# Gated linear recurrence block with layer norms and top-2 expert feed-forward

A Trainium2 kernel in raw Bass for eight cores, and a series of changes to it. Each change is traced through the code, then its result is given.

The kernel normalises 16 row tiles, transposes them, and runs 64 units of f, i and g projections on Tensor, with a gated scan on Vector and the sigmoids on Scalar. It then sums the squares of g into `pss`, projects the result through `wot`, scales it by `rms`, adds the residual in `xr` and normalises again for the router. Routing builds slot and block tables on Vector; gpsimd gathers rows, streams expert weights into `ring` and scatter-adds the expert outputs into `y`. PSUM tensors such as `po`, `pss` and `plog` pass from Tensor to Vector, and others to Scalar. Explicit counting semaphores such as `s_st`, `s_x2`, `s_lg` and `s_lc` order every hand-over between engines.

## The inputs

The reference program's inputs, by name, type and shape, before any split over the cores:

~~~text
L0_attn_hidden_states: float32 [8, 2048, 2048]
L0_attn_Wi: float32 [2048, 2048]
L0_attn_Wf: float32 [2048, 2048]
L0_attn_Wg: float32 [2048, 2048]
L0_attn_g_norm_weight: float32 [2048]
L0_attn_Wo: float32 [2048, 2048]
L0_ffn_router_w: float32 [8, 2048]
L0_ffn_w1: float32 [8, 2048, 1024]
L0_ffn_w2: float32 [8, 2048, 1024]
L0_ffn_w3: float32 [8, 1024, 2048]
~~~

## The kernel

This version passes the check below. Parts that the changes do not touch are left out, as marked.

~~~python
import numpy as np
import ml_dtypes
import itertools
from contextlib import ExitStack
import concourse.bass as bass
import concourse.mybir as mybir
from concourse.bass_utils import run_bass_kernel_spmd
F32 = mybir.dt.float32
BF16 = mybir.dt.bfloat16
AF = mybir.ActivationFunctionType
ALU = mybir.AluOpType
AX = mybir.AxisListType
I32 = mybir.dt.int32
U32 = mybir.dt.uint32
U8 = mybir.dt.uint8
RV = bass.RuntimeValue
L = 2048
DM = 2048
EM = 2048
FF = 1024
NEXP = 8
TL = 16
TD = 16
TEm = 16
EPS = 1e-5
NB = 39
PLACE = [4, 2, 0, 1, 3]
PAIR = 32768
UNIT = 128 * 8192
SKIP = UNIT
_CACHED = {}
UNITS = ([(m, c) for c in range(4) for m in range(4)]
         + [(m, c) for m in range(4, 12) for c in range(4)]
         + [(m, c) for c in range(4) for m in range(12, 16)])
LAST_USE = {m: max(n for n, u in enumerate(UNITS) if u[0] == m) for m in range(16)}
NU = len(UNITS)
class Tally:
    def __init__(self):
        self.n = 0
    def one(self):
        self.n += 1
        return 1
CF_J, CF_B, CF_E, CF_THR, CF_MASK, CF_M, CF_U, CF_P1, CF_PAD, CF_ONE = 0, 128, 168, 176, 191, 319, 351, 357, 358, 359
CF_N = 360
LK_S, LK_D1, LK_D2, LK_PE, LK_SRC, LK_BST, LK_NB, LK_E, LK_N = 0, 1, 2, 3, 4, 5, 6, 7, 8
TB_SRC, TB_N = 3, 9
def _const_bf():
    p = np.arange(128)
    upper = (p[:, None] < p[None, :]).astype(np.float32)
    return np.concatenate([upper, np.ones((128, 128), np.float32)], axis=1).astype(ml_dtypes.bfloat16)
def _const_f():
    c = np.zeros((128, CF_N), np.float32)
    c[:, CF_J:CF_J + 128] = np.arange(128)
    c[:, CF_B:CF_B + 40] = np.arange(40)
    c[:, CF_E:CF_E + 8] = np.arange(8)
    c[:, CF_THR:CF_THR + 15] = 128.0 * np.arange(1, 16)
    c[:, CF_MASK:CF_MASK + 128] = (np.arange(128) % 16 != 0)
    c[:, CF_M:CF_M + 32] = np.arange(32) % 16
    c[:, CF_U:CF_U + 6] = np.arange(6)
    c[:, CF_P1] = np.arange(128) + 1
    c[:, CF_ONE] = 1.0
    c[:, CF_PAD] = np.arange(128) + L + 1
    return c
def _const_look():
    e = np.arange(NEXP)
    t = np.zeros((1, LK_N, NEXP), np.float32)
    place = lambda i: np.array(PLACE)[(3 * e + i) % 5]
    t[0, LK_S] = place(0) * PAIR
    t[0, LK_D1] = place(3) * PAIR
    t[0, LK_D2] = place(4) * PAIR
    t[0, LK_PE] = place(0) + 8 * place(1) + 64 * place(2)
    t[0, LK_SRC] = 6.0 * np.minimum(e + 1, 7) * UNIT
    t[0, LK_E] = e
    return t.reshape(1, LK_N * NEXP)
def free_operands(eng, i, which):
    for o in list(i.ins.ins) + list(i.ins.outs):
        if isinstance(o, mybir.RegisterAccessPattern) and o.reg_ap_offset:
            eng.free_register(bass.RegisterHandle(o.reg_ap_offset, which))
def build():
    nc = bass.Bass("TRN2", target_bir_lowering=False)
    xin = nc.dram_tensor("x", [L, DM], F32, kind="ExternalInput").ap()
    wfig_d = nc.dram_tensor("wfig", [3 * TEm, 128, DM], F32, kind="ExternalInput").ap()
    wo_d = nc.dram_tensor("wo4", [4, 128, 4 * DM], F32, kind="ExternalInput").ap()
    gw_d = nc.dram_tensor("gwv", [128, TEm], F32, kind="ExternalInput").ap()
    rw_d = nc.dram_tensor("rw", [128, TD * NEXP], F32, kind="ExternalInput").ap()
    wffn_d = nc.dram_tensor("wffn", [6 * NEXP, 128, 8192], F32, kind="ExternalInput").ap()
    yout = nc.dram_tensor("y", [L + 128, DM], F32, kind="ExternalOutput").ap()
    ident_dram = nc.inline_tensor(np.eye(128, dtype=ml_dtypes.bfloat16), name="identc")
    xn2d = nc.dram_tensor("xn2d", [L, DM], BF16).ap()
    cbf_dram = nc.inline_tensor(_const_bf(), name="cbfc")
    cf_dram = nc.inline_tensor(_const_f(), name="cfc")
    clk_dram = nc.inline_tensor(_const_look(), name="clkc")
    with ExitStack() as ctx:
        sem = lambda name: ctx.enter_context(nc.semaphore(name))
        s_id = sem("ident_loaded")
        s_cs = sem("consts_loaded")
        s_gwt = sem("gw_loaded")
        s_rw = sem("router_loaded")
        s_yd = sem("pad_rows_set")
        s_x = [sem(f"x{i}") for i in range(4)]
        s_dv = sem("dve_chain")
        s_st = sem("ln1_stats")
        s_ap = sem("ln1_applied")
        s_tx1 = sem("xn_transposed")
        s_te0 = sem("xnT_low_ready")
        s_te1 = sem("xnT_high_ready")
        s_w = [sem(f"wtile{i}") for i in range(12)]
        s_f = sem("f_mm")
        s_i = sem("i_mm")
        s_g = sem("g_mm")
        s_sf = sem("f_sigmoid")
        s_si = sem("i_sigmoid")
        s_t1 = sem("i_silu")
        s_xi = sem("scan_input")
# ... lines 115 to 117 left out
        s_t2 = sem("o_silu")
        s_u = sem("u_ready")
        s_sq = sem("g_squared")
        s_acc = sem("g_squares_added")
        s_wo = [sem(f"wo{i}") for i in range(4)]
        s_ssq = sem("g_square_sums")
        s_xr = [sem(f"xr{i}") for i in range(3)]
        s_om = sem("o_mm")
        s_x2 = sem("x2_ready")
        s_xo = [sem(f"x2_stored{i}") for i in range(3)]
        s_st2 = sem("ln2_stats")
        s_ap2 = sem("ln2_applied")
        s_xd = [sem("xn2_stored0"), sem("xn2_stored1")]
        s_tx2 = sem("xn2_transposed")
        s_te2 = sem("xn2T_ready")
        s_lg = sem("logits_mm")
        s_lc = sem("logits_copied")
        s_rms = sem("sums_read")
        s_da = sem("da")
        s_wa = sem("wa")
        s_rt = sem("route_chain")
        s_m = sem("expert_masks")
        s_clk = sem("look_consts")
        s_pos = sem("positions")
        s_cnt = sem("counts")
        s_jv = sem("slot_onehots")
        s_tabm = sem("slot_tables_summed")
        s_idx = sem("slot_indices")
        s_tab = sem("block_tables")
        s_w0 = [sem(f"first_weights{i}") for i in range(5)]
# ... lines 148 to 155 left out
        s_sg = sem("gate_silu")
        s_h = sem("h_ready")
        s_th = sem("h_transposed")
        s_the = sem("hT_ready")
        s_ym = sem("y_mm")
        s_ya = sem("y_evicted_act")
        s_yv = sem("y_evicted_dve")
        sb = lambda n_, s_, d_: ctx.enter_context(nc.sbuf_tensor(n_, s_, d_))
        ident = sb("identsb", [128, 128], BF16)
        gwt = sb("gwt", [128, 16], F32)
        bnst = sb("bnst", [128, 24], F32)
        nw = sb("newton", [128, 64], F32)
        mv = sb("mv", [128, 2], F32)
        lnsc = sb("lnsc", [128, 32], F32)
        lnb = sb("lnb", [128, 32], F32)
        carry = sb("carry", [128, 16], F32)
        rms = sb("rms", [128, 16], F32)
        wab = sb("wab", [128, 32], F32)
        rwT = sb("rwT", [128, 128], BF16)
        logtm = sb("logtm", [128, 128], F32)
        top8s = sb("top8s", [128, 128], F32)
        idx8 = sb("idx8", [128, 128], U32)
        cbf = sb("cbf", [128, 256], BF16)
        cf = sb("cf", [128, CF_N], F32)
        idxg = sb("idxg", [128, 40], U32)
        idxs = sb("idxs", [128, 40], U32)
        wslot = sb("wslot", [128, 40], F32)
        tblk = sb("tblk", [1, 40 * TB_N], I32)
        tpk = sb("tpk", [1, 20], I32)
        with ExitStack() as st:
            sa = lambda n_, s_, d_: st.enter_context(nc.sbuf_tensor(n_, s_, d_))
# ... lines 187 to 195 left out
        with ExitStack() as st:
            sa = lambda n_, s_, d_: st.enter_context(nc.sbuf_tensor(n_, s_, d_))
            sa("padA", [128, 4 * 8192], BF16)
            xb, xn = [], []
            for i in range(4):
                sa(f"padA{i}", [128, 2048], BF16)
                xb.append(sa(f"xb{i}", [128, DM], F32))
                xn.append(sa(f"xn{i}", [128, DM], BF16))
        with ExitStack() as st:
            sa = lambda n_, s_, d_: st.enter_context(nc.sbuf_tensor(n_, s_, d_))
# ... lines 206 to 213 left out
        with ExitStack() as st:
            sa = lambda n_, s_, d_: st.enter_context(nc.sbuf_tensor(n_, s_, d_))
# ... lines 216 to 222 left out
        with ExitStack() as st:
            sa = lambda n_, s_, d_: st.enter_context(nc.sbuf_tensor(n_, s_, d_))
# ... lines 225 to 230 left out
        with ExitStack() as st:
            sa = lambda n_, s_, d_: st.enter_context(nc.sbuf_tensor(n_, s_, d_))
# ... lines 233 to 241 left out
        with ExitStack() as st:
            ps = lambda n_, s_, d_: st.enter_context(nc.psum_tensor(n_, s_, d_))
# ... lines 244 to 247 left out
        with ExitStack() as st:
            ps = lambda n_, s_, d_: st.enter_context(nc.psum_tensor(n_, s_, d_))
# ... lines 250 to 253 left out
        with ExitStack() as st:
            ps = lambda n_, s_, d_: st.enter_context(nc.psum_tensor(n_, s_, d_))
# ... lines 256 to 258 left out
        with ExitStack() as st:
            ps = lambda n_, s_, d_: st.enter_context(nc.psum_tensor(n_, s_, d_))
# ... lines 261 to 270 left out
        def _(q):
            q.dma_start(out=ident[:], in_=ident_dram.ap()).then_inc(s_id, 16)
            for t in range(TL):
                if t >= 4:
                    q.wait_ge(s_ap, t - 3)
                q.dma_start(out=xb[t % 4][:], in_=xin[t * 128:(t + 1) * 128, :]).then_inc(s_x[t % 4], 16)
                if t == 3:
                    q.dma_start(out=gwt[:], in_=gw_d).then_inc(s_gwt, 16)
            q.dma_start(out=cbf[:], in_=cbf_dram.ap()).then_inc(s_cs, 16)
            q.dma_start(out=cf[:], in_=cf_dram.ap()).then_inc(s_cs, 16)
            q.dma_start(out=yout[L:L + 128, :], in_=xin[0:128, :]).then_inc(s_yd, 16)
            q.wait_ge(s_g, NU)
            for t in range(2):
                q.dma_start(out=xr[t][:], in_=xin[t * 128:(t + 1) * 128, :]).then_inc(s_xr[t], 16)
            q.wait_ge(s_u, NU)
            q.wait_ge(s_acc, NU)
            q.dma_start(out=xr[2][:], in_=xin[256:384, :]).then_inc(s_xr[2], 16)
            for t in range(TL):
                q.wait_ge(s_x2, 4 * t + 4)
                q.dma_start(out=yout[t * 128:(t + 1) * 128, :], in_=xr[t % 3][:]).then_inc(s_xo[t % 3], 16)
                q.wait_ge(s_ap2, t + 1)
                q.dma_start(out=xn2d[t * 128:(t + 1) * 128, :], in_=xn2[t % 2][:]).then_inc(s_xd[t % 2], 16)
                if t + 3 < TL:
                    q.wait_ge(s_xo[t % 3], 16 * (t // 3 + 1))
                    q.dma_start(out=xr[t % 3][:], in_=xin[(t + 3) * 128:(t + 4) * 128, :]).then_inc(s_xr[t % 3], 16)
            q.wait_ge(s_tabm, 1)
            q.dma_start(out=look[:], in_=clk_dram.ap()).then_inc(s_clk, 16)
            q.wait_ge(s_yd, 16)
        @block.gpsimd
        def _(q):
            for j in range(3 * TEm):
                if j >= 12:
                    m, w = divmod(j - 12, 3)
                    q.wait_ge((s_f, s_i, s_g)[w], LAST_USE[m] + 1)
                q.dma_start(out=wtile(j), in_=wfig_d[j]).then_inc(s_w[j % 12], 16)
                if j == 2:
                    q.dma_start(out=rwT[:], in_=rw_d).then_inc(s_rw, 16)
            for c in range(4):
                q.wait_ge(s_g, 52 + 4 * c)
                q.dma_start(out=wot[:, c * 8192:(c + 1) * 8192], in_=wo_d[c]).then_inc(s_wo[c], 16)
            def unit_load(n, s):
                slot = 2 * PLACE[n // 2] + n % 2
                q.dma_start(out=ring[:, slot * 16384:(slot + 1) * 16384].bitcast(BF16),
                            in_=wffn_d[n]).then_inc(s, 16)
            unit_load(0, s_w0[0])
            unit_load(1, s_w0[0])
            q.wait_ge(s_om, 32)
            unit_load(2, s_w0[1])
            unit_load(3, s_w0[1])
            q.wait_ge(s_om, 64)
            unit_load(4, s_w0[2])
            unit_load(5, s_w0[2])
            unit_load(6, s_w0[3])
            def gather(b):
                q.indirect_dma_start(out=xg[b % 2][:], out_offset=None, in_=xn2d,
                                     in_offset=bass.IndirectOffsetOnAxis(ap=idxg[:, b:b + 1], axis=0)
                                     ).then_inc(s_xg[b % 2], 16)
            def scatter(b):
                q.wait_ge(s_ya, 2 * b + 2)
                q.wait_ge(s_yv, 2 * b + 2)
                if b >= 1:
                    q.wait_ge(s_sc[(b - 1) % 2], 16 * ((b - 1) // 2 + 1))
                q.indirect_dma_start(out=yout, out_offset=bass.IndirectOffsetOnAxis(ap=idxs[:, b:b + 1], axis=0),
                                     in_=yb[b % 2][:], in_offset=None,
                                     compute_op=ALU.add).then_inc(s_sc[b % 2], 16)
            src_flat = wffn_d.rearrange("u p c -> (u p c)")
            def ring_load(b, u, dcol, half, s):
# ... lines 338 to 341 left out
                if half:
                    q.reg_alu(rd, rd, half * 16384, ALU.add)
                vs = RV.of_register_unchecked(rs, min_val=0, max_val=47 * UNIT)
                vd = RV.of_register_unchecked(rd, min_val=0, max_val=5 * PAIR - 16384,
# ... lines 346 to 384 left out
        def _(pe):
            def tr1(t):
                pe.wait_ge(s_ap, t + 1)
                for h in range(2):
                    if t >= 1:
                        pe.wait_ge((s_te0, s_te1)[h], t)
                    for k in range(8):
                        i = pe.transpose(out=pt1[h][:, k * 128:(k + 1) * 128],
                                         in_=xn[t % 2][:, h * 1024 + k * 128:h * 1024 + (k + 1) * 128],
                                         identity=ident[:])
                    i.then_inc(s_tx1, 1)
            def proj(pt, j, c):
                for k in range(TD):
                    i = pe.matmul(out=pt[:], lhsT=wtile(j)[:, k * 128:(k + 1) * 128], rhs=xnT4[:, c, k, :],
                                  start=(k == 0), stop=(k == TD - 1))
                return i
# ... lines 401 to 403 left out
            for n, (m, c) in enumerate(UNITS):
# ... lines 405 to 416 left out
                proj(pi[n % 2], 3 * m + 1, c).then_inc(s_i, 1)
                if n + 4 < TL:
                    tr1(n + 4)
                if c == 0:
                    pe.wait_ge(s_w[(3 * m + 2) % 12], 16 * (3 * m // 12 + 1))
                if n >= 2:
                    pe.wait_ge(s_sq, n - 1)
                    pe.wait_ge(s_u, n - 1)
                proj(pg[n % 2], 3 * m + 2, c).then_inc(s_g, 1)
            def sums(t0, t1):
                for t in range(t0, t1):
                    i = pe.matmul(out=pss[:, t:t + 1], lhsT=acc[:, t * 128:(t + 1) * 128],
                                  rhs=cf[:, CF_ONE:CF_ONE + 1], start=True, stop=True)
                i.then_inc(s_ssq, 1)
            def oproj(t, q4, es):
                for e in es:
                    i = pe.matmul(out=po[q4][:], lhsT=u_at(e, t // 4)[:, t % 4 * 128:(t % 4 + 1) * 128],
                                  rhs=wot[:, e * 2048 + q4 * 512:e * 2048 + (q4 + 1) * 512],
                                  start=(e == 0), stop=(e == 15))
                return i
            def tr2(t):
                pe.wait_ge(s_ap2, t + 1)
                for h in range(2):
                    if t >= 1:
                        pe.wait_ge(s_te2, 2 * t - 1 + h)
                    for k in range(8):
                        i = pe.transpose(out=pt2[h][:, k * 128:(k + 1) * 128],
                                         in_=xn2[t % 2][:, h * 1024 + k * 128:h * 1024 + (k + 1) * 128],
                                         identity=ident[:])
                    i.then_inc(s_tx2, 1)
            def logits(t):
                pe.wait_ge(s_te2, 2 * t + 2)
                if t >= 1:
                    pe.wait_ge(s_lc, t)
                else:
                    pe.wait_ge(s_u, NU)
                for k in range(TD):
                    i = pe.matmul(out=plog[:, t * 8:(t + 1) * 8], lhsT=xn2T[t % 2][:, k * 128:(k + 1) * 128],
                                  rhs=rwT[:, k * 8:(k + 1) * 8], start=(k == 0), stop=(k == TD - 1))
                i.then_inc(s_lg, 1)
            pe.wait_ge(s_cs, 32)
            pe.wait_ge(s_rw, 16)
            pe.wait_ge(s_acc, 60)
            pe.wait_ge(s_u, NU - 1)
            pe.wait_ge(s_sq, NU)
            pe.wait_ge(s_sf, NU)
            pe.wait_ge(s_t1, NU)
            sums(0, 12)
            for c in range(3):
                pe.wait_ge(s_wo[c], 16)
            for q4 in range(4):
                oproj(0, q4, range(12))
            pe.wait_ge(s_wo[3], 16)
            for q4 in range(4):
                oproj(0, q4, range(12, 16)).then_inc(s_om, 1)
            pe.wait_ge(s_acc, NU)
            pe.wait_ge(s_rms, 1)
            sums(12, 16)
            pe.wait_ge(s_u, NU)
            for t in range(1, TL):
                for q4 in range(4):
                    pe.wait_ge(s_x2, 4 * (t - 1) + q4 + 1)
                    oproj(t, q4, range(16)).then_inc(s_om, 1)
                if t >= 2:
                    logits(t - 2)
                tr2(t - 1)
            logits(TL - 2)
            tr2(TL - 1)
            logits(TL - 1)
            pe.wait_ge(s_m, 1)
            pe.matmul(out=psPos[:, 0:128], lhsT=cbf[:, 0:128], rhs=mbf[:, 0:128], start=True, stop=False)
# ... lines 488 to 496 left out
            def tr_x(b, h):
                if h == 0:
                    pe.wait_ge(s_xg[b % 2], 16 * (b // 2 + 1))
                if 2 * b + h >= 1:
                    pe.wait_ge(s_te, 2 * b + h)
                for k in range(8):
                    i = pe.transpose(out=ptx[:, k * 128:(k + 1) * 128],
                                     in_=xg[b % 2][:, h * 1024 + k * 128:h * 1024 + (k + 1) * 128],
                                     identity=ident[:])
                i.then_inc(s_tx, 1)
            def tr_h(b, h):
                pe.wait_ge(s_h, 2 * b + h + 1)
                for k in range(4):
                    f = h * 4 + k
                    i = pe.transpose(out=pth[:, f * 128:(f + 1) * 128], in_=hb[:, f * 128:(f + 1) * 128],
                                     identity=ident[:])
                i.then_inc(s_th, 1)
# ... lines 514 to 516 left out
            def mm(dst, lhs, r, off, start, stop):
                x = pe.alloc_register(f"addr{next(cnt)}")
                pe.reg_alu(x, r, off, ALU.add)
                vx = RV.of_register_unchecked(x, min_val=0, max_val=5 * PAIR - 1024,
                                              guaranteed_mod_val=0, out_of_modulus=1024)
                i = pe.matmul(out=dst, lhsT=lhs, rhs=ring[:, bass.ds(vx, 1024)].bitcast(BF16),
                              start=start, stop=stop)
                free_operands(pe, i, x.engine)
                pe.free_register(x)
                return i
            def up(b, pt, r, fh, ks):
                for k in ks:
                    i = mm(pt[fh][:], xgT[b % 2][:, k * 128:(k + 1) * 128], r, k * 2048 + fh * 1024,
                           k == 0, k == 15)
                return i
            def down(q4, ks):
                for k in ks:
                    i = mm(pyq[q4 % 2][:], hT[:, k * 128:(k + 1) * 128], rw[2], k * 4096 + q4 * 1024,
                           k == 0, k == 7)
                return i
# ... lines 537 to 596 left out
        def _(v):
            k = Tally()
            def rsqrt(dst, n):
                x, y, z, a = (nw[:, 16 * i:16 * i + n] for i in range(4))
                v.wait_ge(s_dv, k.n)
                v.tensor_single_scalar(out=a.bitcast(I32), in_=x.bitcast(I32), scalar=1,
                                       op=ALU.arith_shift_right).then_inc(s_dv, k.one())
                v.wait_ge(s_dv, k.n)
                v.tensor_scalar(y.bitcast(I32), a.bitcast(I32), -1, 0x5f3759df, ALU.mult, ALU.add).then_inc(s_dv, k.one())
                for i, c in enumerate((1.0, 0.25, 0.0625)):
                    v.wait_ge(s_dv, k.n)
                    v.tensor_tensor(out=a, in0=x, in1=y, op=ALU.mult).then_inc(s_dv, k.one())
                    v.wait_ge(s_dv, k.n)
                    v.scalar_tensor_tensor(out=a, in0=a, scalar=c, in1=y, op0=ALU.mult,
                                           op1=ALU.mult).then_inc(s_dv, k.one())
                    v.wait_ge(s_dv, k.n)
                    v.scalar_tensor_tensor(out=z, in0=a, scalar=-3.0, in1=y, op0=ALU.add,
                                           op1=ALU.mult).then_inc(s_dv, k.one())
                    y, z = z, y
                v.wait_ge(s_dv, k.n)
                v.tensor_scalar_mul(dst, y, -0.125).then_inc(s_dv, k.one())
                v.wait_ge(s_dv, k.n)
            def stats(src, i, done):
                for j in range(4):
                    v.bn_stats(out=bnst[:, j * 6:(j + 1) * 6],
                               in_=src[:, j * 512:(j + 1) * 512]).then_inc(s_dv, k.one())
                finish_stats(i, done)
            def finish_stats(i, done):
                v.wait_ge(s_dv, k.n)
                v.bn_aggr(out=mv[:], in_=bnst[:]).then_inc(s_dv, k.one())
                v.wait_ge(s_dv, k.n)
                v.tensor_scalar_add(nw[:, 0:1], mv[:, 1:2], EPS).then_inc(s_dv, k.one())
                rsqrt(lnsc[:, i:i + 1], 1)
                v.scalar_tensor_tensor(out=lnb[:, i:i + 1], in0=mv[:, 0:1], scalar=-1.0, in1=lnsc[:, i:i + 1],
                                       op0=ALU.mult, op1=ALU.mult).then_inc(done, 1)
            def stats1(t):
                v.wait_ge(s_x[t % 4], 16 * (t // 4 + 1))
                if t >= 1:
                    v.wait_ge(s_st, t)
                stats(xb[t % 4], t, s_st)
            def evict1(t):
                v.wait_ge(s_tx1, 2 * t + 2)
                v.tensor_copy(out=xnT4[:, t // 4, 8:16, t % 4 * 128:(t % 4 + 1) * 128],
                              in_=pt1[1][:].rearrange("p (k l) -> p k l", k=8)).then_inc(s_te1, 1)
            stats1(0)
            stats1(1)
            for t in range(4):
                if t + 2 <= 4:
                    stats1(t + 2)
                evict1(t)
            v.wait_ge(s_gwt, 16)
            for n, (m, c) in enumerate(UNITS):
                p = n % 2
                v.wait_ge(s_si, n + 1)
                v.tensor_tensor(out=xs[p][:], in0=xs[p][:], in1=pi[p][:], op=ALU.mult).then_inc(s_t1, 1)
                v.wait_ge(s_t1, n + 1)
                v.wait_ge(s_sf, n + 1)
                v.scalar_tensor_tensor(out=xs[p][:], in0=gate[p][:], scalar=1.0, in1=xs[p][:],
                                       op0=ALU.subtract, op1=ALU.mult).then_inc(s_xi, 1)
                if n + 4 < TL:
                    evict1(n + 4)
                v.wait_ge(s_xi, n + 1)
                if c > 0:
                    v.wait_ge(s_cy, sum(1 for _, c_ in UNITS[:n] if c_ < 3))
                v.tensor_tensor_scan(out=ob[p][:], data0=gate[p][:], data1=xs[p][:],
                                     initial=carry[:, m:m + 1] if c > 0 else 0.0,
                                     op0=ALU.mult, op1=ALU.subtract).then_inc(s_scan, 1)
                v.wait_ge(s_scan, n + 1)
                if c < 3:
                    v.tensor_copy(out=carry[:, m:m + 1], in_=ob[p][:, 511:512]).then_inc(s_cy, 1)
                if n + 5 < TL:
                    stats1(n + 5)
                v.wait_ge(s_so, n + 1)
# ... lines 670 to 672 left out
                v.scalar_tensor_tensor(out=u_at(m, c), in0=pg[p][:], scalar=gwt[:, m:m + 1], in1=xs[p][:],
                                       op0=ALU.mult, op1=ALU.mult).then_inc(s_u, 1)
                v.wait_ge(s_sq, n + 1)
                a_c = acc[:, c * 512:(c + 1) * 512]
                if m == 0:
                    v.tensor_copy(out=a_c, in_=gq[p][:]).then_inc(s_acc, 1)
                else:
                    v.wait_ge(s_acc, n)
                    v.tensor_tensor(out=a_c, in0=a_c, in1=gq[p][:], op=ALU.add).then_inc(s_acc, 1)
            def rms_of(t0, t1, n):
                v.wait_ge(s_ssq, n)
                v.tensor_scalar(nw[:, 0:t1 - t0], pss[:, t0:t1], 1.0 / EM, EPS, ALU.mult,
                                ALU.add).then_inc(s_rms, 1)
                v.wait_ge(s_rms, n)
                rsqrt(rms[:, t0:t1], t1 - t0)
            def router(t):
                c8 = slice(t * 8, (t + 1) * 8)
                v.wait_ge(s_lg, t + 1)
                v.tensor_copy(out=logtm[:, c8], in_=plog[:, c8]).then_inc(s_lc, 1)
                v.wait_ge(s_lc, t + 1)
                v.max(out=top8s[:, c8], in_=logtm[:, c8]).then_inc(s_dv, k.one())
                v.wait_ge(s_dv, k.n)
                v.max_index(out=idx8[:, c8], in_max=top8s[:, c8], in_values=logtm[:, c8]).then_inc(s_dv, k.one())
            rms_of(0, 12, 1)
            for t in range(TL):
                if t == 1:
                    rms_of(12, 16, 2)
                if t >= 3:
                    router(t - 3)
                v.wait_ge(s_xr[t % 3], 16 * (t // 3 + 1))
                for q4 in range(4):
                    cs = slice(q4 * 512, (q4 + 1) * 512)
                    v.wait_ge(s_om, 4 * t + q4 + 1)
                    v.scalar_tensor_tensor(out=xr[t % 3][:, cs], in0=po[q4][:], scalar=rms[:, t:t + 1],
                                           in1=xr[t % 3][:, cs], op0=ALU.mult, op1=ALU.add).then_inc(s_x2, 1)
                    v.wait_ge(s_x2, 4 * t + q4 + 1)
                    if t >= 1 and q4 == 0:
                        v.wait_ge(s_st2, t)
                    v.bn_stats(out=bnst[:, q4 * 6:(q4 + 1) * 6], in_=xr[t % 3][:, cs]).then_inc(s_dv, k.one())
                finish_stats(16 + t, s_st2)
            for t in range(TL - 3, TL):
                router(t)
            v.wait_ge(s_dv, k.n)
            t8v = top8s[:].rearrange("p (m c) -> p m c", m=TL)
            v.tensor_tensor(out=wab[:, 0:16], in0=t8v[:, :, 1:2], in1=t8v[:, :, 0:1],
                            op=ALU.subtract).then_inc(s_da, 1)
            v.wait_ge(s_cs, 32)
            idxf, oh, mf, pf_ = rsm[:, 0:32], rsm[:, 32:288], rsm[:, 288:416], rsm[:, 416:544]
            v.tensor_copy(out=idxf.rearrange("p (s m) -> p s m", s=2),
                          in_=idx8[:].rearrange("p (m c) -> p c m", c=8)[:, 0:2, :]).then_inc(s_rt, 1)
            v.wait_ge(s_rt, 1)
            v.tensor_tensor(out=oh.rearrange("p (x e) -> p x e", e=8), in0=idxf.unsqueeze(2).to_broadcast([128, 32, 8]),
                            in1=cf[:, CF_E:CF_E + 8].unsqueeze(1).to_broadcast([128, 32, 8]),
# ... lines 726 to 728 left out
            me = mbf[:, 0:128].rearrange("p (e m) -> p e m", e=8)
            v.tensor_tensor(out=me, in0=oh4[:, 0], in1=oh4[:, 1], op=ALU.add).then_inc(s_rt, 1)
            v.wait_ge(s_rt, 3)
            v.tensor_tensor_scan(out=pf_, data0=cf[:, CF_MASK:CF_MASK + 128], data1=mbf[:, 0:128], initial=0.0,
                                 op0=ALU.mult, op1=ALU.add).then_inc(s_rt, 1)
            v.wait_ge(s_rt, 4)
            v.tensor_copy(out=mbf[:, 256:264], in_=pf_.rearrange("p (e m) -> p e m", e=8)[:, :, 15]).then_inc(s_rt, 1)
# ... lines 736 to 747 left out
            v.tensor_reduce(out=nbf, in_=thr.rearrange("p (e j) -> p e j", e=8), axis=AX.X,
                            op=ALU.add).then_inc(s_rt, 1)
            v.wait_ge(s_rt, 9)
            v.tensor_scalar_add(nbf, nbf, 1.0).then_inc(s_rt, 1)
            v.wait_ge(s_rt, 10)
            v.tensor_tensor_scan(out=bstf, data0=cbf[:, 128:136], data1=nbf, initial=0.0,
                                 op0=ALU.mult, op1=ALU.add).then_inc(s_rt, 1)
            v.wait_ge(s_rt, 11)
            v.tensor_sub(bstf, bstf, nbf).then_inc(s_rt, 1)
# ... lines 757 to 759 left out
            v.scalar_tensor_tensor(out=slot.rearrange("p (e m) -> p e m", e=8),
                                   in0=bstf.unsqueeze(2).to_broadcast([128, 8, 16]), scalar=128.0,
                                   in1=psPos[:, 0:128].rearrange("p (e m) -> p e m", e=8),
                                   op0=ALU.mult, op1=ALU.add).then_inc(s_rt, 1)
            v.wait_ge(s_rt, 13)
            slot_me = slot.rearrange("p (e m) -> p m e", e=8)
# ... lines 766 to 771 left out
            v.tensor_reduce(out=sl, in_=prod.rearrange("p (x e) -> p x e", e=8), axis=AX.X,
                            op=ALU.add).then_inc(s_rt, 1)
            v.wait_ge(s_rt, 16)
            v.tensor_copy(out=sli, in_=sl).then_inc(s_rt, 1)
# ... lines 776 to 785 left out
            v.tensor_copy(out=w32[:, 16:32], in_=wab[:, 16:32]).then_inc(s_rt, 1)
            v.tensor_scalar(w32[:, 0:16], wab[:, 16:32], -1.0, 1.0, ALU.mult, ALU.add).then_inc(s_rt, 1)
            v.wait_ge(s_rt, 23)
            v.tensor_copy(out=whb, in_=w32).then_inc(s_rt, 1)
# ... lines 790 to 815 left out
            v.scalar_tensor_tensor(out=tf, in0=psTab[:, 40:80], scalar=128.0, in1=tf,
                                   op0=ALU.mult, op1=ALU.add).then_inc(s_rt, 1)
            v.wait_ge(s_rt, 34)
            v.tensor_scalar(idxg[:], tf, -1.0, 0.0, ALU.add, ALU.max).then_inc(s_rt, 1)
            v.scalar_tensor_tensor(out=idxs[:], in0=tf, scalar=-1.0, in1=pad,
                                   op0=ALU.add, op1=ALU.add).then_inc(s_rt, 1)
            v.tensor_copy(out=wslot[:], in_=psTab[:, 80:120]).then_inc(s_rt, 1)
            v.wait_ge(s_rt, 37)
            v.tensor_tensor(out=wslot[:], in0=wslot[:], in1=psTab[:, 120:160], op=ALU.add).then_inc(s_idx, 1)
            v.wait_ge(s_idx, 1)
            v.wait_ge(s_clk, 16)
# ... lines 827 to 839 left out
            for i in range(LK_N):
                v.tensor_tensor(out=pr3, in0=oh3, in1=look[0:1, i * 8:i * 8 + 8].unsqueeze(1).to_broadcast([1, 40, 8]),
                                op=ALU.mult).then_inc(s_rt, 1)
                v.wait_ge(s_rt, 43 + 2 * i)
                v.tensor_reduce(out=fl(i), in_=pr3, axis=AX.X, op=ALU.add).then_inc(s_rt, 1)
                v.wait_ge(s_rt, 44 + 2 * i)
            n = 42 + 2 * LK_N
# ... lines 847 to 850 left out
            v.scalar_tensor_tensor(out=tpk[0:1, :], in0=pk2[:, 1, :], scalar=512.0, in1=pk2[:, 0, :],
                                   op0=ALU.mult, op1=ALU.add).then_inc(s_rt, 1)
            v.tensor_tensor(out=cd(0), in0=cf[0:1, CF_B:CF_B + 40], in1=fl(LK_BST), op=ALU.subtract).then_inc(s_rt, 1)
            v.tensor_single_scalar(out=cd(1), in_=fl(LK_E), scalar=6.5, op=ALU.is_lt).then_inc(s_rt, 1)
# ... lines 855 to 860 left out
            v.scalar_tensor_tensor(out=q3, in0=fl(LK_NB).unsqueeze(1).to_broadcast([1, 4, 40]), scalar=-1.0,
                                   in1=cf[0:1, CF_U:CF_U + 4].unsqueeze(2).to_broadcast([1, 4, 40]),
                                   op0=ALU.add, op1=ALU.mult).then_inc(s_rt, 1)
            v.wait_ge(s_rt, n + 7)
            v.tensor_tensor(out=cd(3), in0=cd(3), in1=cd(1), op=ALU.mult).then_inc(s_rt, 1)
            v.scalar_tensor_tensor(out=q3, in0=cd(0).unsqueeze(1).to_broadcast([1, 4, 40]), scalar=-4.0, in1=q3,
                                   op0=ALU.mult, op1=ALU.add).then_inc(s_rt, 1)
            v.wait_ge(s_rt, n + 9)
            r3 = cnd[0:1, 360:520].rearrange("p (u b) -> p u b", u=4)
# ... lines 870 to 878 left out
            v.scalar_tensor_tensor(out=s6, in0=cf[0:1, CF_U:CF_U + 6].unsqueeze(2).to_broadcast([1, 6, 40]),
                                   scalar=float(UNIT), in1=fl(LK_SRC).unsqueeze(1).to_broadcast([1, 6, 40]),
                                   op0=ALU.mult, op1=ALU.add).then_inc(s_rt, 1)
            v.wait_ge(s_rt, n + 14)
            v.scalar_tensor_tensor(out=s6, in0=s6, scalar=float(SKIP), in1=c6, op0=ALU.add,
# ... lines 884 to 908 left out
        def _(a):
            def apply1(t):
                a.wait_ge(s_st, t + 1)
                if t >= 2:
                    a.wait_ge(s_tx1, 2 * (t - 2) + 2)
                a.activation(out=xn[t % 2][:], in_=xb[t % 4][:], func=AF.Identity, bias=lnb[:, t:t + 1],
                             scale=lnsc[:, t:t + 1]).then_inc(s_ap, 1)
            def evict0(t):
                a.wait_ge(s_tx1, 2 * t + 1)
                a.activation(out=xnT4[:, t // 4, 0:8, t % 4 * 128:(t % 4 + 1) * 128],
                             in_=pt1[0][:].rearrange("p (k l) -> p k l", k=8), func=AF.Copy).then_inc(s_te0, 1)
# ... lines 920 to 925 left out
            for n in range(NU):
# ... lines 927 to 932 left out
                if n >= 2:
                    a.wait_ge(s_u, n - 1)
                a.activation(out=xs[p][:], in_=pi[p][:], func=AF.Sigmoid).then_inc(s_si, 1)
                if n + 4 < TL:
# ... lines 937 to 945 left out
            def evict2(t):
                for h in range(2):
                    a.wait_ge(s_tx2, 2 * t + h + 1)
                    if t >= 2 and h == 0:
                        a.wait_ge(s_lg, t - 1)
                    a.activation(out=xn2T[t % 2][:, h * 1024:(h + 1) * 1024], in_=pt2[h][:],
                                 func=AF.Copy).then_inc(s_te2, 1)
            a.wait_ge(s_ssq, 2)
            for t in range(TL):
                if t >= 1:
                    evict2(t - 1)
                a.wait_ge(s_st2, t + 1)
                if t >= 2:
                    a.wait_ge(s_xd[t % 2], 16 * (t // 2))
                a.activation(out=xn2[t % 2][:], in_=xr[t % 3][:], func=AF.Identity, bias=lnb[:, 16 + t:17 + t],
                             scale=lnsc[:, 16 + t:17 + t]).then_inc(s_ap2, 1)
            evict2(TL - 1)
            a.wait_ge(s_da, 1)
            a.activation(out=wab[:, 16:32], in_=wab[:, 0:16], func=AF.Sigmoid).then_inc(s_wa, 1)
            a.wait_ge(s_idx, 1)
            def evict_x(b, h):
                a.wait_ge(s_tx, 2 * b + h + 1)
                a.activation(out=xgT[b % 2][:, h * 1024:(h + 1) * 1024], in_=ptx[:], func=AF.Copy).then_inc(s_te, 1)
# ... lines 969 to 987 left out
def _ffn_tiles(w1, w2, w3):
    up = lambda w: w.reshape(NEXP, 2, 8, 128, FF).transpose(0, 1, 3, 2, 4).reshape(NEXP, 2, 128, 8192)
    dn = lambda w: w.reshape(NEXP, 2, 4, 128, DM).transpose(0, 1, 3, 2, 4).reshape(NEXP, 2, 128, 8192)
    t = np.concatenate([up(w1), up(w2), dn(w3)], axis=1)
    return np.ascontiguousarray(t.reshape(6 * NEXP, 128, 8192))
def _fig_tiles(ws):
    t = [w.reshape(TEm, 128, TD, 128).transpose(0, 3, 2, 1) for w in ws]
    return np.ascontiguousarray(np.stack(t, axis=1).reshape(3 * TEm, 128, DM))
# ... lines 996 to 1017 left out
~~~

## The check

Each version is built for the chip and then run in the instruction-level simulator with its race detector on. The run must end, and the outputs must be finite and agree with the reference within bounds. A version can fail by a data race (a PSUM bank conflict among them), a semaphore race, a deadlock, NaN or inf, wrong values, a read of memory that it has not written, or a refusal by the build. The simulator fills memory that was never written with NaN and refuses most reads of bytes that still belong to an earlier tile.

## Change 1, to the kernel above

~~~diff
--- before.py
+++ after.py
@@ -56,7 +56,8 @@
     c[:, CF_THR:CF_THR + 15] = 128.0 * np.arange(1, 16)
     c[:, CF_MASK:CF_MASK + 128] = (np.arange(128) % 16 != 0)
     c[:, CF_M:CF_M + 32] = np.arange(32) % 16
-    c[:, CF_U:CF_U + 6] = np.arange(6)
+    c[:, CF_U:CF_U + 5] = [0, 2, 0, 2, 4]
+    c[:, CF_U + 5] = 1
     c[:, CF_P1] = np.arange(128) + 1
     c[:, CF_ONE] = 1.0
     c[:, CF_PAD] = np.arange(128) + L + 1
@@ -86,12 +87,14 @@
     wffn_d = nc.dram_tensor("wffn", [6 * NEXP, 128, 8192], F32, kind="ExternalInput").ap()
     yout = nc.dram_tensor("y", [L + 128, DM], F32, kind="ExternalOutput").ap()
     ident_dram = nc.inline_tensor(np.eye(128, dtype=ml_dtypes.bfloat16), name="identc")
+    wbf = nc.dram_tensor("wbf", [6 * NEXP, 128, 8192], BF16).ap()
     xn2d = nc.dram_tensor("xn2d", [L, DM], BF16).ap()
     cbf_dram = nc.inline_tensor(_const_bf(), name="cbfc")
     cf_dram = nc.inline_tensor(_const_f(), name="cfc")
     clk_dram = nc.inline_tensor(_const_look(), name="clkc")
     with ExitStack() as ctx:
         sem = lambda name: ctx.enter_context(nc.semaphore(name))
+        s_pre = sem("weights_in_bf16")
         s_id = sem("ident_loaded")
         s_cs = sem("consts_loaded")
         s_gwt = sem("gw_loaded")
@@ -99,6 +102,9 @@
         s_yd = sem("pad_rows_set")
         s_x = [sem(f"x{i}") for i in range(4)]
         s_dv = sem("dve_chain")
+        s_hf = sem("rstd_consts_set")
+        s_mv = sem("mean_var")
+        s_pw = sem("rstd_chain")
         s_st = sem("ln1_stats")
         s_ap = sem("ln1_applied")
         s_tx1 = sem("xn_transposed")
@@ -165,7 +171,9 @@
         gwt = sb("gwt", [128, 16], F32)
         bnst = sb("bnst", [128, 24], F32)
         nw = sb("newton", [128, 64], F32)
-        mv = sb("mv", [128, 2], F32)
+        mv = sb("mv", [128, 64], F32)
+        hf = sb("hf", [128, 3], F32)
+        pw = sb("pw", [128, 2], F32)
         lnsc = sb("lnsc", [128, 32], F32)
         lnb = sb("lnb", [128, 32], F32)
         carry = sb("carry", [128, 16], F32)
@@ -298,12 +306,40 @@
             q.wait_ge(s_yd, 16)
         @block.gpsimd
         def _(q):
+            np_ = Tally()
+            def rstd(i, done):
+                q.wait_ge(s_mv, i + 1)
+                if i >= 1:
+                    q.wait_ge(s_pw, np_.n)
+                    q.wait_ge(s_st, min(i, TL))
+                if i > TL:
+                    q.wait_ge(s_st2, i - TL)
+                q.tensor_tensor(out=pw[:, 0:1], in0=mv[:, 2 * i + 1:2 * i + 2], in1=hf[:, 1:2],
+                                op=ALU.add).then_inc(s_pw, np_.one())
+                q.tensor_tensor(out=pw[:, 1:2], in0=mv[:, 2 * i:2 * i + 1], in1=hf[:, 2:3],
+                                op=ALU.mult).then_inc(s_pw, np_.one())
+                q.wait_ge(s_pw, np_.n)
+                q.tensor_tensor(out=lnsc[:, i:i + 1], in0=pw[:, 0:1], in1=hf[:, 0:1],
+                                op=ALU.pow).then_inc(s_pw, np_.one())
+                q.wait_ge(s_pw, np_.n)
+                q.tensor_tensor(out=lnb[:, i:i + 1], in0=pw[:, 1:2], in1=lnsc[:, i:i + 1],
+                                op=ALU.mult).then_inc(done, 1)
+            q.wait_ge(s_x[1], 16)
+            q.wait_ge(s_hf, 3)
             for j in range(3 * TEm):
+                if j == 3:
+                    for t in range(4):
+                        rstd(t, s_st)
+                if j == 6:
+                    rstd(4, s_st)
+                if j == 12:
+                    for t in range(5, TL):
+                        rstd(t, s_st)
                 if j >= 12:
                     m, w = divmod(j - 12, 3)
                     q.wait_ge((s_f, s_i, s_g)[w], LAST_USE[m] + 1)
                 q.dma_start(out=wtile(j), in_=wfig_d[j]).then_inc(s_w[j % 12], 16)
-                if j == 2:
+                if j == 11:
                     q.dma_start(out=rwT[:], in_=rw_d).then_inc(s_rw, 16)
             for c in range(4):
                 q.wait_ge(s_g, 52 + 4 * c)
@@ -314,9 +350,13 @@
                             in_=wffn_d[n]).then_inc(s, 16)
             unit_load(0, s_w0[0])
             unit_load(1, s_w0[0])
+            for t in range(8):
+                rstd(TL + t, s_st2)
             q.wait_ge(s_om, 32)
             unit_load(2, s_w0[1])
             unit_load(3, s_w0[1])
+            for t in range(8, TL):
+                rstd(TL + t, s_st2)
             q.wait_ge(s_om, 64)
             unit_load(4, s_w0[2])
             unit_load(5, s_w0[2])
@@ -616,28 +656,25 @@
                 v.wait_ge(s_dv, k.n)
                 v.tensor_scalar_mul(dst, y, -0.125).then_inc(s_dv, k.one())
                 v.wait_ge(s_dv, k.n)
-            def stats(src, i, done):
+            def stats(src, i):
                 for j in range(4):
                     v.bn_stats(out=bnst[:, j * 6:(j + 1) * 6],
                                in_=src[:, j * 512:(j + 1) * 512]).then_inc(s_dv, k.one())
-                finish_stats(i, done)
-            def finish_stats(i, done):
+                finish_stats(i)
+            def finish_stats(i):
                 v.wait_ge(s_dv, k.n)
-                v.bn_aggr(out=mv[:], in_=bnst[:]).then_inc(s_dv, k.one())
-                v.wait_ge(s_dv, k.n)
-                v.tensor_scalar_add(nw[:, 0:1], mv[:, 1:2], EPS).then_inc(s_dv, k.one())
-                rsqrt(lnsc[:, i:i + 1], 1)
-                v.scalar_tensor_tensor(out=lnb[:, i:i + 1], in0=mv[:, 0:1], scalar=-1.0, in1=lnsc[:, i:i + 1],
-                                       op0=ALU.mult, op1=ALU.mult).then_inc(done, 1)
+                v.bn_aggr(out=mv[:, 2 * i:2 * i + 2], in_=bnst[:]).then_inc(s_mv, 1)
             def stats1(t):
                 v.wait_ge(s_x[t % 4], 16 * (t // 4 + 1))
                 if t >= 1:
-                    v.wait_ge(s_st, t)
-                stats(xb[t % 4], t, s_st)
+                    v.wait_ge(s_mv, t)
+                stats(xb[t % 4], t)
             def evict1(t):
                 v.wait_ge(s_tx1, 2 * t + 2)
                 v.tensor_copy(out=xnT4[:, t // 4, 8:16, t % 4 * 128:(t % 4 + 1) * 128],
                               in_=pt1[1][:].rearrange("p (k l) -> p k l", k=8)).then_inc(s_te1, 1)
+            for i, val in enumerate((-0.5, EPS, -1.0)):
+                v.memset(hf[:, i:i + 1], val).then_inc(s_hf, 1)
             stats1(0)
             stats1(1)
             for t in range(4):
@@ -707,9 +744,9 @@
                                            in1=xr[t % 3][:, cs], op0=ALU.mult, op1=ALU.add).then_inc(s_x2, 1)
                     v.wait_ge(s_x2, 4 * t + q4 + 1)
                     if t >= 1 and q4 == 0:
-                        v.wait_ge(s_st2, t)
+                        v.wait_ge(s_mv, TL + t)
                     v.bn_stats(out=bnst[:, q4 * 6:(q4 + 1) * 6], in_=xr[t % 3][:, cs]).then_inc(s_dv, k.one())
-                finish_stats(16 + t, s_st2)
+                finish_stats(TL + t)
             for t in range(TL - 3, TL):
                 router(t)
             v.wait_ge(s_dv, k.n)
~~~

The change moves the layer-norm reciprocal deviations from Vector to gpsimd as `rstd`, rewrites the constants at `CF_U`, declares `wbf` and `s_pre`, and loads `rwT` later. Two things are to be checked: whether every `s_mv` count that `rstd` awaits is reachable from work queued before it, and whether the `CF_U` values give `q3` and `s6` the unit numbers that match the `wffn_d` layout.

`finish_stats(i)` raises `s_mv` once per tile, and `rstd(i, done)` waits for `i + 1`. At `j == 3` weight tiles 0 to 2 are issued; `stats1(3)` stands behind `evict1(0)`, which needs no gpsimd call but `rstd(0, s_st)`. `stats1(n + 5)` runs in units 0 to 10, whose `m` is 0 to 3, so weight tiles 0 to 11, all issued before `j == 12`, suffice. The second norm's calls are split around the wait for `s_om` at 32. Every count is reachable.

`_ffn_tiles` stores six units per expert: 0 and 1 from `w1`, 2 and 3 from `w2`, 4 and 5 from `w3`. `s6` forms six source offsets as the six `CF_U` columns times `UNIT` plus `fl(LK_SRC)`. Those columns held 0 to 5 and now hold 0, 2, 0, 2, 4, 1; `q3` gets 0, 2, 0, 2 for 0 to 3.

The offsets name units 0 and 2 twice and never 3 or 5. `down` reads 8 steps of 4096, a whole `PAIR` of 32768, so later experts multiply with wrong halves and the outputs are wrong.

Verdict: it gives wrong values.

Result: the version gave wrong values.

~~~text
output 0 (8, 2048, 2048): relative error 7.996e-02 (under 2e-2 is asked for); farthest at (0, 2, 431): 1.0706641674041748 for 1.6437208652496338
~~~

## Change 2, to the kernel above

~~~diff
--- before.py
+++ after.py
@@ -99,6 +99,9 @@
         s_yd = sem("pad_rows_set")
         s_x = [sem(f"x{i}") for i in range(4)]
         s_dv = sem("dve_chain")
+        s_hf = sem("rstd_consts_set")
+        s_mv = sem("mean_var")
+        s_pw = sem("rstd_chain")
         s_st = sem("ln1_stats")
         s_ap = sem("ln1_applied")
         s_tx1 = sem("xn_transposed")
@@ -165,7 +168,9 @@
         gwt = sb("gwt", [128, 16], F32)
         bnst = sb("bnst", [128, 24], F32)
         nw = sb("newton", [128, 64], F32)
-        mv = sb("mv", [128, 2], F32)
+        mv = sb("mv", [128, 64], F32)
+        hf = sb("hf", [128, 3], F32)
+        pw = sb("pw", [128, 2], F32)
         lnsc = sb("lnsc", [128, 32], F32)
         lnb = sb("lnb", [128, 32], F32)
         carry = sb("carry", [128, 16], F32)
@@ -298,12 +303,40 @@
             q.wait_ge(s_yd, 16)
         @block.gpsimd
         def _(q):
+            np_ = Tally()
+            def rstd(i, done):
+                q.wait_ge(s_mv, i + 1)
+                if i >= 1:
+                    q.wait_ge(s_pw, np_.n)
+                    q.wait_ge(s_st, min(i, TL))
+                if i > TL:
+                    q.wait_ge(s_st2, i - TL)
+                q.tensor_tensor(out=pw[:, 0:1], in0=mv[:, 2 * i + 1:2 * i + 2], in1=hf[:, 1:2],
+                                op=ALU.add).then_inc(s_pw, np_.one())
+                q.tensor_tensor(out=pw[:, 1:2], in0=mv[:, 2 * i:2 * i + 1], in1=hf[:, 2:3],
+                                op=ALU.mult).then_inc(s_pw, np_.one())
+                q.wait_ge(s_pw, np_.n)
+                q.tensor_tensor(out=lnsc[:, i:i + 1], in0=pw[:, 0:1], in1=hf[:, 0:1],
+                                op=ALU.pow).then_inc(s_pw, np_.one())
+                q.wait_ge(s_pw, np_.n)
+                q.tensor_tensor(out=lnb[:, i:i + 1], in0=pw[:, 1:2], in1=lnsc[:, i:i + 1],
+                                op=ALU.mult).then_inc(done, 1)
+            q.wait_ge(s_x[1], 16)
+            q.wait_ge(s_hf, 3)
             for j in range(3 * TEm):
+                if j == 3:
+                    for t in range(4):
+                        rstd(t, s_st)
+                if j == 6:
+                    rstd(4, s_st)
+                if j == 12:
+                    for t in range(5, TL):
+                        rstd(t, s_st)
                 if j >= 12:
                     m, w = divmod(j - 12, 3)
                     q.wait_ge((s_f, s_i, s_g)[w], LAST_USE[m] + 1)
                 q.dma_start(out=wtile(j), in_=wfig_d[j]).then_inc(s_w[j % 12], 16)
-                if j == 2:
+                if j == 11:
                     q.dma_start(out=rwT[:], in_=rw_d).then_inc(s_rw, 16)
             for c in range(4):
                 q.wait_ge(s_g, 52 + 4 * c)
@@ -314,6 +347,8 @@
                             in_=wffn_d[n]).then_inc(s, 16)
             unit_load(0, s_w0[0])
             unit_load(1, s_w0[0])
+            for t in range(8):
+                rstd(TL + t, s_st2)
             q.wait_ge(s_om, 32)
             unit_load(2, s_w0[1])
             unit_load(3, s_w0[1])
@@ -446,10 +481,6 @@
                     i.then_inc(s_tx2, 1)
             def logits(t):
                 pe.wait_ge(s_te2, 2 * t + 2)
-                if t >= 1:
-                    pe.wait_ge(s_lc, t)
-                else:
-                    pe.wait_ge(s_u, NU)
                 for k in range(TD):
                     i = pe.matmul(out=plog[:, t * 8:(t + 1) * 8], lhsT=xn2T[t % 2][:, k * 128:(k + 1) * 128],
                                   rhs=rwT[:, k * 8:(k + 1) * 8], start=(k == 0), stop=(k == TD - 1))
@@ -616,28 +647,25 @@
                 v.wait_ge(s_dv, k.n)
                 v.tensor_scalar_mul(dst, y, -0.125).then_inc(s_dv, k.one())
                 v.wait_ge(s_dv, k.n)
-            def stats(src, i, done):
+            def stats(src, i):
                 for j in range(4):
                     v.bn_stats(out=bnst[:, j * 6:(j + 1) * 6],
                                in_=src[:, j * 512:(j + 1) * 512]).then_inc(s_dv, k.one())
-                finish_stats(i, done)
-            def finish_stats(i, done):
+                finish_stats(i)
+            def finish_stats(i):
                 v.wait_ge(s_dv, k.n)
-                v.bn_aggr(out=mv[:], in_=bnst[:]).then_inc(s_dv, k.one())
-                v.wait_ge(s_dv, k.n)
-                v.tensor_scalar_add(nw[:, 0:1], mv[:, 1:2], EPS).then_inc(s_dv, k.one())
-                rsqrt(lnsc[:, i:i + 1], 1)
-                v.scalar_tensor_tensor(out=lnb[:, i:i + 1], in0=mv[:, 0:1], scalar=-1.0, in1=lnsc[:, i:i + 1],
-                                       op0=ALU.mult, op1=ALU.mult).then_inc(done, 1)
+                v.bn_aggr(out=mv[:, 2 * i:2 * i + 2], in_=bnst[:]).then_inc(s_mv, 1)
             def stats1(t):
                 v.wait_ge(s_x[t % 4], 16 * (t // 4 + 1))
                 if t >= 1:
-                    v.wait_ge(s_st, t)
-                stats(xb[t % 4], t, s_st)
+                    v.wait_ge(s_mv, t)
+                stats(xb[t % 4], t)
             def evict1(t):
                 v.wait_ge(s_tx1, 2 * t + 2)
                 v.tensor_copy(out=xnT4[:, t // 4, 8:16, t % 4 * 128:(t % 4 + 1) * 128],
                               in_=pt1[1][:].rearrange("p (k l) -> p k l", k=8)).then_inc(s_te1, 1)
+            for i, val in enumerate((-0.5, EPS, -1.0)):
+                v.memset(hf[:, i:i + 1], val).then_inc(s_hf, 1)
             stats1(0)
             stats1(1)
             for t in range(4):
@@ -707,9 +735,9 @@
                                            in1=xr[t % 3][:, cs], op0=ALU.mult, op1=ALU.add).then_inc(s_x2, 1)
                     v.wait_ge(s_x2, 4 * t + q4 + 1)
                     if t >= 1 and q4 == 0:
-                        v.wait_ge(s_st2, t)
+                        v.wait_ge(s_mv, TL + t)
                     v.bn_stats(out=bnst[:, q4 * 6:(q4 + 1) * 6], in_=xr[t % 3][:, cs]).then_inc(s_dv, k.one())
-                finish_stats(16 + t, s_st2)
+                finish_stats(TL + t)
             for t in range(TL - 3, TL):
                 router(t)
             v.wait_ge(s_dv, k.n)
~~~

The change moves the layer-norm reciprocal deviations to gpsimd as `rstd`, loads `rwT` later, and removes the `s_lc` and `s_u` waits from `logits`. Two things are to be checked: whether `s_st2` can reach every count awaited for `xn2` before gpsimd's wait for `s_om` at 64 must pass, and whether matmuls into `plog` stay ordered against `router`'s copies from its bank.

gpsimd calls `rstd(TL + t, s_st2)` for `t in range(8)` only, so `s_st2` stops at 8. Scalar's `xn2` for tile 8 waits for `s_st2` at 9, and `tr2(8)` waits for `s_ap2` at 9. Tensor meets `tr2(8)` at the end of loop step 9, with `s_om` at 40, while gpsimd stands at `q.wait_ge(s_om, 64)`. No later call raises `s_st2` to 9, so that is a deadlock, but it is met only in step 9.

In step 3 Tensor waits for `s_x2` up to 12, all supplied by Vector's step 2. `logits(1)` then waits for `s_te2` at 4, from `evict2(1)`, and writes `plog[:, 8:16]`. `router(0)` opens Vector's step 3, after the last `s_x2` increment awaited, and copies `plog[:, 0:8]`. Its increment of `s_lc` is no longer awaited by Tensor, so nothing orders the copy before the write.

The Trainium skill, page "PSUM — Partial Sum Buffer", states that a Tensor write and a Vector read of one bank and quadrant collide even on disjoint columns. This race is met six steps before the deadlock.

Verdict: it fails with a data race.

Result: the version failed with a data race.

~~~text
PsumBankConflict: PSUM bank conflict (core 0): PE WRITE(plog) and the earlier DVE READ(plog) both use PSUM bank 5, partitions 0-31, and nothing orders them: the earlier instruction is DVE instruction #585 and engine PE is only synchronized with DVE instructions through #582. Two engines may not access one 2048-byte PSUM bank within the same 32-partition quadrant at the same time, reads included and whether or not their bytes overlap (here partitions 0-127 on DVE and 0-127 on PE): the bank is one single-ported RAM per partition and the hardware does not arbitrate. On trn2 the NEFF runs to completion and NRT reports TRAINIUM_NC_ERROR_TYPE_PSUM_COLLISION (NRT_EXEC_COMPLETED_WITH_ERR, code 1004), a colliding read can return corrupted data and a colliding Activation or DVE write is mostly dropped; measured for every pairing of a PE write, an Activation read or write and a DVE read or write in one block, clean across quadrants and across banks. Order the two with a semaphore wait, or put them on different banks. (neuron-cc's scheduler fences such pairs, in a pass concourse does not run; Tile serializes the accesses to each PSUM bank.)
[cut]
~~~

## Change 3, to the kernel above

~~~diff
--- before.py
+++ after.py
@@ -131,8 +131,6 @@
         s_tx2 = sem("xn2_transposed")
         s_te2 = sem("xn2T_ready")
         s_lg = sem("logits_mm")
-        s_lc = sem("logits_copied")
-        s_rms = sem("sums_read")
         s_da = sem("da")
         s_wa = sem("wa")
         s_rt = sem("route_chain")
@@ -446,10 +444,6 @@
                     i.then_inc(s_tx2, 1)
             def logits(t):
                 pe.wait_ge(s_te2, 2 * t + 2)
-                if t >= 1:
-                    pe.wait_ge(s_lc, t)
-                else:
-                    pe.wait_ge(s_u, NU)
                 for k in range(TD):
                     i = pe.matmul(out=plog[:, t * 8:(t + 1) * 8], lhsT=xn2T[t % 2][:, k * 128:(k + 1) * 128],
                                   rhs=rwT[:, k * 8:(k + 1) * 8], start=(k == 0), stop=(k == TD - 1))
@@ -457,7 +451,6 @@
             pe.wait_ge(s_cs, 32)
             pe.wait_ge(s_rw, 16)
             pe.wait_ge(s_acc, 60)
-            pe.wait_ge(s_u, NU - 1)
             pe.wait_ge(s_sq, NU)
             pe.wait_ge(s_sf, NU)
             pe.wait_ge(s_t1, NU)
@@ -470,7 +463,6 @@
             for q4 in range(4):
                 oproj(0, q4, range(12, 16)).then_inc(s_om, 1)
             pe.wait_ge(s_acc, NU)
-            pe.wait_ge(s_rms, 1)
             sums(12, 16)
             pe.wait_ge(s_u, NU)
             for t in range(1, TL):
@@ -682,14 +674,13 @@
             def rms_of(t0, t1, n):
                 v.wait_ge(s_ssq, n)
                 v.tensor_scalar(nw[:, 0:t1 - t0], pss[:, t0:t1], 1.0 / EM, EPS, ALU.mult,
-                                ALU.add).then_inc(s_rms, 1)
-                v.wait_ge(s_rms, n)
+                                ALU.add).then_inc(s_dv, k.one())
                 rsqrt(rms[:, t0:t1], t1 - t0)
             def router(t):
                 c8 = slice(t * 8, (t + 1) * 8)
                 v.wait_ge(s_lg, t + 1)
-                v.tensor_copy(out=logtm[:, c8], in_=plog[:, c8]).then_inc(s_lc, 1)
-                v.wait_ge(s_lc, t + 1)
+                v.tensor_copy(out=logtm[:, c8], in_=plog[:, c8]).then_inc(s_dv, k.one())
+                v.wait_ge(s_dv, k.n)
                 v.max(out=top8s[:, c8], in_=logtm[:, c8]).then_inc(s_dv, k.one())
                 v.wait_ge(s_dv, k.n)
                 v.max_index(out=idx8[:, c8], in_max=top8s[:, c8], in_values=logtm[:, c8]).then_inc(s_dv, k.one())
@@ -697,8 +688,6 @@
             for t in range(TL):
                 if t == 1:
                     rms_of(12, 16, 2)
-                if t >= 3:
-                    router(t - 3)
                 v.wait_ge(s_xr[t % 3], 16 * (t // 3 + 1))
                 for q4 in range(4):
                     cs = slice(q4 * 512, (q4 + 1) * 512)
@@ -710,6 +699,8 @@
                         v.wait_ge(s_st2, t)
                     v.bn_stats(out=bnst[:, q4 * 6:(q4 + 1) * 6], in_=xr[t % 3][:, cs]).then_inc(s_dv, k.one())
                 finish_stats(16 + t, s_st2)
+                if t >= 3:
+                    router(t - 3)
             for t in range(TL - 3, TL):
                 router(t)
             v.wait_ge(s_dv, k.n)
~~~

The change drops `s_lc`, `s_rms` and several Tensor waits, counts the Vector steps on `s_dv`, and calls `router` after `finish_stats`. Two things are to be checked: whether `sums(12, 16)` writes `pss` only when `rms_of(0, 12, 1)` is not reading that bank, and whether each `logits` write to `plog` is ordered against `router`'s copy of the preceding tile.

`sums(0, 12)` raises `s_ssq` to 1, and `rms_of(0, 12, 1)` on Vector waits for that before its `tensor_scalar` reads `pss[:, 0:12]`. Tensor meanwhile issues `oproj(0, q4, ...)`, waits for `s_acc` at `NU`, and in `sums(12, 16)` writes `pss[:, 12:16]` in the same bank. The 64th `s_acc` increment comes from the last unit's addition, which stands ahead of `rms_of` in Vector's program. The read itself now raises only `s_dv`, which no printed Tensor line awaits. Tensor can therefore write while Vector still reads; the Trainium skill, page "PSUM — Partial Sum Buffer", calls that a collision that the hardware does not arbitrate.

For `t` up to 13, `logits(t)` runs in Tensor's step `t + 2`, having waited for `s_x2` only through Vector's step `t + 1`. `router(t - 1)` now closes Vector's step `t + 2`, and its copy raises only `s_dv`. The `plog` copies are thus unordered too, a second fault. `sums(12, 16)` precedes the loop that calls `logits`, so the race on `pss` is met first.

Verdict: it fails with a data race.

Result: the version failed with a data race.

~~~text
PsumBankConflict: PSUM bank conflict (core 0): PE WRITE(pss) and the earlier DVE READ(pss) both use PSUM bank 4, partitions 0-31, and nothing orders them: the earlier instruction is DVE instruction #753 and engine PE is only synchronized with DVE instructions through #752. Two engines may not access one 2048-byte PSUM bank within the same 32-partition quadrant at the same time, reads included and whether or not their bytes overlap (here partitions 0-127 on DVE and 0-127 on PE): the bank is one single-ported RAM per partition and the hardware does not arbitrate. On trn2 the NEFF runs to completion and NRT reports TRAINIUM_NC_ERROR_TYPE_PSUM_COLLISION (NRT_EXEC_COMPLETED_WITH_ERR, code 1004), a colliding read can return corrupted data and a colliding Activation or DVE write is mostly dropped; measured for every pairing of a PE write, an Activation read or write and a DVE read or write in one block, clean across quadrants and across banks. Order the two with a semaphore wait, or put them on different banks. (neuron-cc's scheduler fences such pairs, in a pass concourse does not run; Tile serializes the accesses to each PSUM bank.)
[cut]
~~~

## Change 4, to the kernel above

~~~diff
--- before.py
+++ after.py
@@ -99,6 +99,9 @@
         s_yd = sem("pad_rows_set")
         s_x = [sem(f"x{i}") for i in range(4)]
         s_dv = sem("dve_chain")
+        s_hf = sem("rstd_consts_set")
+        s_mv = sem("mean_var")
+        s_pw = sem("rstd_chain")
         s_st = sem("ln1_stats")
         s_ap = sem("ln1_applied")
         s_tx1 = sem("xn_transposed")
@@ -165,7 +168,9 @@
         gwt = sb("gwt", [128, 16], F32)
         bnst = sb("bnst", [128, 24], F32)
         nw = sb("newton", [128, 64], F32)
-        mv = sb("mv", [128, 2], F32)
+        mv = sb("mv", [128, 64], F32)
+        hf = sb("hf", [128, 3], F32)
+        pw = sb("pw", [128, 2], F32)
         lnsc = sb("lnsc", [128, 32], F32)
         lnb = sb("lnb", [128, 32], F32)
         carry = sb("carry", [128, 16], F32)
@@ -298,7 +303,35 @@
             q.wait_ge(s_yd, 16)
         @block.gpsimd
         def _(q):
+            np_ = Tally()
+            def rstd(i, done):
+                q.wait_ge(s_mv, i + 1)
+                if i >= 1:
+                    q.wait_ge(s_pw, np_.n)
+                    q.wait_ge(s_st, min(i, TL))
+                if i > TL:
+                    q.wait_ge(s_st2, i - TL)
+                q.tensor_tensor(out=pw[:, 0:1], in0=mv[:, 2 * i + 1:2 * i + 2], in1=hf[:, 1:2],
+                                op=ALU.add).then_inc(s_pw, np_.one())
+                q.tensor_tensor(out=pw[:, 1:2], in0=mv[:, 2 * i:2 * i + 1], in1=hf[:, 2:3],
+                                op=ALU.mult).then_inc(s_pw, np_.one())
+                q.wait_ge(s_pw, np_.n)
+                q.tensor_tensor(out=lnsc[:, i:i + 1], in0=pw[:, 0:1], in1=hf[:, 0:1],
+                                op=ALU.pow).then_inc(s_pw, np_.one())
+                q.wait_ge(s_pw, np_.n)
+                q.tensor_tensor(out=lnb[:, i:i + 1], in0=pw[:, 1:2], in1=lnsc[:, i:i + 1],
+                                op=ALU.mult).then_inc(done, 1)
+            q.wait_ge(s_x[1], 16)
+            q.wait_ge(s_hf, 3)
             for j in range(3 * TEm):
+                if j == 3:
+                    for t in range(4):
+                        rstd(t, s_st)
+                if j == 6:
+                    rstd(4, s_st)
+                if j == 12:
+                    for t in range(5, TL):
+                        rstd(t, s_st)
                 if j >= 12:
                     m, w = divmod(j - 12, 3)
                     q.wait_ge((s_f, s_i, s_g)[w], LAST_USE[m] + 1)
@@ -314,9 +347,13 @@
                             in_=wffn_d[n]).then_inc(s, 16)
             unit_load(0, s_w0[0])
             unit_load(1, s_w0[0])
+            for t in range(8):
+                rstd(TL + t, s_st2)
             q.wait_ge(s_om, 32)
             unit_load(2, s_w0[1])
             unit_load(3, s_w0[1])
+            for t in range(8, TL):
+                rstd(TL + t, s_st2)
             q.wait_ge(s_om, 64)
             unit_load(4, s_w0[2])
             unit_load(5, s_w0[2])
@@ -616,28 +653,25 @@
                 v.wait_ge(s_dv, k.n)
                 v.tensor_scalar_mul(dst, y, -0.125).then_inc(s_dv, k.one())
                 v.wait_ge(s_dv, k.n)
-            def stats(src, i, done):
+            def stats(src, i):
                 for j in range(4):
                     v.bn_stats(out=bnst[:, j * 6:(j + 1) * 6],
                                in_=src[:, j * 512:(j + 1) * 512]).then_inc(s_dv, k.one())
-                finish_stats(i, done)
-            def finish_stats(i, done):
+                finish_stats(i)
+            def finish_stats(i):
                 v.wait_ge(s_dv, k.n)
-                v.bn_aggr(out=mv[:], in_=bnst[:]).then_inc(s_dv, k.one())
-                v.wait_ge(s_dv, k.n)
-                v.tensor_scalar_add(nw[:, 0:1], mv[:, 1:2], EPS).then_inc(s_dv, k.one())
-                rsqrt(lnsc[:, i:i + 1], 1)
-                v.scalar_tensor_tensor(out=lnb[:, i:i + 1], in0=mv[:, 0:1], scalar=-1.0, in1=lnsc[:, i:i + 1],
-                                       op0=ALU.mult, op1=ALU.mult).then_inc(done, 1)
+                v.bn_aggr(out=mv[:, 2 * i:2 * i + 2], in_=bnst[:]).then_inc(s_mv, 1)
             def stats1(t):
                 v.wait_ge(s_x[t % 4], 16 * (t // 4 + 1))
                 if t >= 1:
-                    v.wait_ge(s_st, t)
-                stats(xb[t % 4], t, s_st)
+                    v.wait_ge(s_mv, t)
+                stats(xb[t % 4], t)
             def evict1(t):
                 v.wait_ge(s_tx1, 2 * t + 2)
                 v.tensor_copy(out=xnT4[:, t // 4, 8:16, t % 4 * 128:(t % 4 + 1) * 128],
                               in_=pt1[1][:].rearrange("p (k l) -> p k l", k=8)).then_inc(s_te1, 1)
+            for i, val in enumerate((-0.5, EPS, -1.0)):
+                v.memset(hf[:, i:i + 1], val).then_inc(s_hf, 1)
             stats1(0)
             stats1(1)
             for t in range(4):
@@ -707,9 +741,9 @@
                                            in1=xr[t % 3][:, cs], op0=ALU.mult, op1=ALU.add).then_inc(s_x2, 1)
                     v.wait_ge(s_x2, 4 * t + q4 + 1)
                     if t >= 1 and q4 == 0:
-                        v.wait_ge(s_st2, t)
+                        v.wait_ge(s_mv, TL + t)
                     v.bn_stats(out=bnst[:, q4 * 6:(q4 + 1) * 6], in_=xr[t % 3][:, cs]).then_inc(s_dv, k.one())
-                finish_stats(16 + t, s_st2)
+                finish_stats(TL + t)
             for t in range(TL - 3, TL):
                 router(t)
             v.wait_ge(s_dv, k.n)
~~~

The change computes the layer-norm scale and bias on gpsimd in `rstd`, with a power operation and per-tile columns of `mv`, between weight loads. Two things are to be checked: whether each `s_mv` count awaited by `rstd` is reachable with only the loads issued ahead of it, and whether every `bn_stats` that reuses `bnst` follows the `bn_aggr` that reads its previous contents.

`finish_stats(i)` raises `s_mv` once per tile, and `rstd(i, done)` waits for `i + 1`. At `j == 3` weight tiles 0 to 2 are issued; `stats1(3)` stands behind `evict1(0)`, which needs no gpsimd call but `rstd(0, s_st)`, and `stats1(4)` behind `evict1(1)`, which needs `rstd(1, s_st)`. `stats1(n + 5)` runs in units 0 to 10, whose `m` is 0 to 3: weight tiles 0 to 11, all issued before `j == 12`. In the second norm, products for tile `t` follow `tr2(t - 2)`, which needs `s_st2` at `t - 1`, an earlier call. Eight calls precede the wait for `s_om` at 32 and eight the wait for 64, so no circle forms.

`stats1(t)` waits for `s_mv` at `t`, so the preceding `bn_aggr` has read `bnst`; the second norm waits for `TL + t`. Its tile 0 has no such wait, but `evict1(15)` awaited `s_tx1` at 32. `tr1(15)` follows `s_ap` at 16, that follows `s_st` at 16, and `rstd(15, s_st)` awaited `s_mv` at 16. Every reuse of `bnst` is ordered.

Verdict: it passes the check.

Result: the version passed the check.
